# A change to a kernel

A Trainium2 kernel in raw Bass. Each change is traced through the code before it is run; then its result is given, and at the end why.

## The inputs

From the reference program:

~~~python
kernel_name = 'mk_perceiver_d2_seqx_r8_6a43cc'
~~~

The reference program's inputs, by name, type and shape:

~~~text
x: float32 [32, 64, 128]
ctx_1024: float32 [32, 1601, 128]
mask_Bx1xSxS2_if1: int32 [32, 1, 64, 1601]
L0_xattn_Wq: float32 [128, 128]
L0_xattn_Wk: float32 [128, 128]
L0_xattn_Wv: float32 [128, 128]
L0_xattn_gru_wih: float32 [384, 128]
L0_xattn_gru_whh: float32 [384, 128]
L0_xattn_gru_bih: float32 [384]
L0_xattn_gru_bhh: float32 [384]
L0_xattn_slot_norm_w: float32 [128]
L0_xattn_input_norm_w: float32 [128]
L0_attn_q_proj: float32 [128, 32]
L0_attn_k_proj: float32 [128, 32]
L0_ffn_gate_weight: float32 [8, 128]
L0_ffn_ln_gamma: float32 [128]
L0_ffn_ln_beta: float32 [128]
L0_ffn_wi: float32 [8, 128, 512]
L0_ffn_wo: float32 [8, 512, 128]
L0_ffn_conf_w1: float32 [64, 128]
L0_ffn_conf_b1: float32 [64]
L0_ffn_conf_w2: float32 [1, 64]
L0_ffn_conf_b2: float32 [1]
L0_ffn_comp_w: float32 [1, 128]
L0_ffn_comp_b: float32 [1]
L1_xattn_Wq: float32 [128, 128]
L1_xattn_Wk: float32 [128, 128]
L1_xattn_Wv: float32 [128, 128]
L1_xattn_Wo: float32 [128, 128]
L1_xattn_bo: float32 [128]
L1_attn_Wq: float32 [128, 128]
L1_attn_Wk: float32 [128, 128]
L1_attn_Wv: float32 [128, 256]
L1_attn_Wg: float32 [128, 256]
L1_attn_Wo: float32 [256, 128]
L1_attn_g_norm_w: float32 [32]
L1_ffn_gate_w: float32 [128, 8]
L1_ffn_ew1: float32 [8, 128, 256]
L1_ffn_ew2: float32 [8, 128, 256]
L1_ffn_ew3: float32 [8, 256, 128]
L1_ffn_sw1: float32 [128, 256]
L1_ffn_sw2: float32 [128, 256]
L1_ffn_sw3: float32 [256, 128]
~~~

## The kernel

This version passes the check below. Parts that the changes do not touch are left out, as marked.

~~~python
import concourse.bass as bass
from concourse import mybir
from contextlib import ExitStack
fp32 = mybir.dt.float32
bf16 = mybir.dt.bfloat16
i32 = mybir.dt.int32
ALU = mybir.AluOpType
ACT = mybir.ActivationFunctionType
AX = mybir.AxisListType
B, S, D, M = 32, 64, 128, 1601
T = B * S // 128
NC_ = -(-M // 128)
FULL = M // 128
TAIL = M - 128 * FULL
GROUPS = [(c, min(4, FULL - c)) for c in range(0, FULL, 4)]
# ... lines 16 to 25 left out
def bc(ap, n):
    return ap.unsqueeze(2).to_broadcast([ap.shape[0], ap.shape[1], n])
class Memory:
# ... lines 29 to 31 left out
    def sb(self, name, shape, dt=fp32):
        return self.ctx.enter_context(self.nc.sbuf_tensor(f"{self.tag}_{name}", shape, dt))
    def ps(self, name, shape=(128, 512), dt=fp32):
        return self.ctx.enter_context(self.nc.psum_tensor(f"{self.tag}_{name}", list(shape), dt))
# ... lines 36 to 46 left out
HALVES = [slice(0, T // 2), slice(T // 2, T)]
def norm_dve(nc, dve, link, X, XN, work, st, s, eps):
    for h in HALVES:
        link(nc.vector.tensor_reduce(out=st[:, 0, h], in_=X[:, h, :], op=ALU.add, axis=AX.X))
# ... lines 51 to 54 left out
        link(nc.vector.tensor_reduce(out=st[:, 2, h], in_=work[:, h, :], op=ALU.add, axis=AX.X))
# ... lines 56 to 67 left out
def transpose_pe(nc, pe, XN, banks, ident, s):
    for q in range(T // 4):
        pe.wait_ge(s.normed, q // 2 + 1)
        for j in range(4):
            last = nc.tensor.transpose(banks[q][:, 128 * j:128 * j + 128], XN[:, 4 * q + j, :], ident[:, :])
# ... lines 73 to 77 left out
def transpose_out_act(nc, act, XNT, banks, s):
    for q in range(1, T // 4, 2):
        act.wait_ge(s.transposed, q + 1)
        nc.scalar.activation(XNT[:, 512 * q:512 * q + 512], banks[q][:, :], ACT.Copy).then_inc(s.xnt_act, 1)
def norm_block(nc, c, tag, eps=1e-5, x_out=False):
    with ExitStack() as ctx:
        m = Memory(nc, ctx, tag)
        work, st = m.sb("work", [128, T, D]), m.sb("stats", [128, 5, T])
        banks = [m.ps(f"bank{q}") for q in range(T // 4)]
        s, own = NormSems(m), m.sem("dve_own")
        with nc.Block() as block:
# ... lines 89 to 100 left out
            def _(pe):
                transpose_pe(nc, pe, c.XN, banks, c.ident, s)
class Common:
    pass
def setup_stage(nc, c, p):
    with ExitStack() as ctx:
# ... lines 107 to 111 left out
        mq_ps, wc_ps = m.ps("mq"), m.ps("wc")
# ... lines 113 to 116 left out
        with nc.Block() as block:
# ... lines 118 to 126 left out
            def _(pool):
                nc.gpsimd.memset(c.ones[:, :], 1.0)
                nc.gpsimd.memset(c.half[:, :], -0.5)
                nc.gpsimd.memset(c.ident[:, :], 0.0).then_inc(zeroed, 1)
                pool.wait_ge(zeroed, 1)
                nc.gpsimd.affine_select(out=c.ident[:, :], in_=c.ident[:, :], compare_op=ALU.not_equal, fill=1.0,
# ... lines 133 to 151 left out
def slot_attention_stage(nc, c, ctx_dram, ctxT_dram):
    R, L, NB = 3, 4, 2
    TURN = R * L
    STEPS = B // NB * R
    EPS = 1e-6
    with ExitStack() as ctx:
        m = Memory(nc, ctx, "sa")
        pn = [[m.sb(f"pn{l}{b}", [128, NC_, D + 1]) for b in range(NB)] for l in range(L)]
        pT = [[m.sb(f"ctxT{l}{b}", [128, NC_ * 128]) for b in range(NB)] for l in range(L)]
        e = [[m.sb(f"e{l}{b}", [128, NC_, S]) for b in range(NB)] for l in range(L)]
        ms = [[m.sb(f"ms{l}{b}", [128, 3, NC_]) for b in range(NB)] for l in range(L)]
        col = [[m.sb(f"col{l}{b}", [128, 3, NC_]) for b in range(NB)] for l in range(L)]
        sq = [m.sb(f"ctx_sq{b}", [128, NC_, D]) for b in range(NB)]
# ... lines 165 to 170 left out
        Sb = [m.ps(f"scores{b}", [128, 1024]) for b in range(NB)]
        QB, G = m.ps("query"), m.ps("gates")
        U = [m.ps(f"u{k}") for k in range(2)]
        squared, meansq, rstd, normed, slots_in, out_turned, added = (m.sem(n) for n in (
            "ctx_squared", "ctx_meansq", "ctx_rstd", "ctx_norms", "slots_in", "out_turned", "x_added"))
        (sl_sq, q_nat, sl_meansq, sl_rstd, q_scaled, q_turned, q_ready, scored, centred, scaled, exped, slot_sum, weight, attn,
         summed, u_inv, u_scaled, u_turned, u_ready, gates, rz, n_in, n_out, slots) = (m.sem(n) for n in (
            "slots_squared", "q_natural", "slots_meansq", "slots_rstd", "q_scaled", "q_turned", "q_ready", "scored", "centred",
            "scaled", "exped", "slot_sum_inv", "weight", "attn_ready", "u_summed", "u_inv", "u_scaled", "u_turned", "u_ready",
# ... lines 180 to 198 left out
        with nc.Block() as block:
            @block.sync
            def _(sp):
# ... lines 202 to 204 left out
                def load_rows(p, l):
                    for b in range(NB):
                        rows = ctx_dram[NB * p + b, :, :]
                        sp.dma_start(pn[l][b][:, 0:FULL, 0:D], rows[0:128 * FULL, :].rearrange("(c p) d -> p c d", p=128)).then_inc(rows_loaded[l][b], 16)
                        sp.dma_start(pn[l][b][0:TAIL, FULL, 0:D], rows[128 * FULL:M, :]).then_inc(rows_loaded[l][b], 16)
# ... lines 210 to 220 left out
            def _(pool):
                def norms(p, l, b):
                    pool.wait_ge(meansq, turn_of[p, b])
                    nc.gpsimd.tensor_tensor(ms[l][b][:, 2, :], ms[l][b][:, 1, :], c.half[:, 0:NC_], ALU.pow).then_inc(rstd, 1)
                    pool.wait_ge(rstd, turn_of[p, b])
                    nc.gpsimd.tensor_tensor(pn[l][b][:, :, D:D + 1], ms[l][b][:, 1, :].unsqueeze(2), ms[l][b][:, 2, :].unsqueeze(2), ALU.mult).then_inc(normed, 1)
# ... lines 227 to 230 left out
                def scale(s, b):
# ... lines 232 to 234 left out
                    nc.gpsimd.tensor_tensor(e[l][b][:, :, :], e[l][b][:, :, :], bc(ms[l][b][:, 2, :], S), ALU.mult).then_inc(scaled, 1)
                def weigh(s, b):
                    l = s % L
                    pool.wait_ge(slot_sum, NB * s + b + 1)
                    nc.gpsimd.tensor_tensor(col[l][b][:, 2, :], col[l][b][:, 1, :], ms[l][b][:, 2, :], ALU.mult).then_inc(weight, 1)
                    pool.wait_ge(weight, NB * s + b + 1)
                    nc.gpsimd.tensor_tensor(e[l][b][:, :, :], e[l][b][:, :, :], bc(col[l][b][:, 2, :], S), ALU.mult).then_inc(attn, 1)
# ... lines 242 to 245 left out
                for s in range(STEPS):
# ... lines 247 to 250 left out
                    for b in range(NB):
                        weigh(s, b)
# ... lines 253 to 255 left out
            def _(act):
# ... lines 257 to 263 left out
                def scale_q(s):
                    act.wait_ge(sl_rstd, s + 1)
                    nc.scalar.activation(qn[:, :], QB[:, 0:128], ACT.Copy, scale=sc[s % L][:, 1:2]).then_inc(q_scaled, 1)
                def copy_q(s):
                    act.wait_ge(q_turned, s + 1)
                    nc.scalar.activation(qT[s % 2][:, :], QB[:, 0:128], ACT.Copy).then_inc(q_ready, 1)
                def exp(s, b):
                    l = s % L
                    act.wait_ge(scaled, NB * s + b + 1)
                    nc.scalar.activation(e[l][b][:, :, :], e[l][b][:, :, :], ACT.Exp).then_inc(exped, 1)
                def scale_update(t):
                    act.wait_ge(u_inv, t + 1)
                    nc.scalar.activation(un[:, :], U[t % 2][:, 0:D], ACT.Copy, scale=sc[t % L][:, 3:4]).then_inc(u_scaled, 1)
                def copy_update(t):
                    act.wait_ge(u_turned, t + 1)
                    nc.scalar.activation(uT[:, :], U[t % 2][:, 0:128], ACT.Copy).then_inc(u_ready, 1)
# ... lines 280 to 320 left out
            def _(dve):
# ... lines 322 to 328 left out
                def centre(s, b, link):
                    l = s % L
                    view = Sb[b][:, 0:NC_ * S].rearrange("p (c s) -> p c s", s=S)
                    dve.wait_ge(scored, NB * s + b + 1)
                    link(nc.vector.tensor_reduce(out=col[l][b][:, 0, :], in_=view, op=ALU.max, axis=AX.X))
                    nc.vector.tensor_tensor(e[l][b][:, :, :], view, bc(col[l][b][:, 0, :], S), ALU.subtract).then_inc(centred, 1)
                def total(s, b, link):
                    l = s % L
                    dve.wait_ge(exped, NB * s + b + 1)
# ... lines 338 to 363 left out
                for l in range(L):
                    for b in range(NB):
                        nc.vector.memset(pT[l][b][:, M:NC_ * 128], 0.0)
                        last = nc.vector.memset(pn[l][b][:, FULL, 0:D], 0.0)
# ... lines 368 to 398 left out
            def _(pe):
                def score(s, b):
# ... lines 401 to 407 left out
                    for ch in range(NC_):
                        last = nc.tensor.matmul(Sb[b][:, S * ch:S * ch + S], pT[l][b][:, 128 * ch:128 * ch + 128],
                                                qT[s % 2][:, S * b:S * b + S], start=True, stop=True)
                    last.then_inc(scored, 1)
                def sums(s):
# ... lines 413 to 420 left out
                    for ch in range(NC_):
                        h = 128 if ch < FULL else TAIL
                        for b in range(NB):
                            last = nc.tensor.matmul(U[s % 2][S * b:S * b + S, 0:D + 1], e[l][b][0:h, ch, :],
                                                    pn[l][b][0:h, ch, :], start=(ch == 0), stop=(ch == NC_ - 1))
                    last.then_inc(summed, 1)
                def turn_update(t):
                    pe.wait_ge(u_scaled, t + 1)
                    nc.tensor.transpose(U[t % 2][:, 0:128], un[:, :], c.ident[:, :]).then_inc(u_turned, 1)
# ... lines 430 to 438 left out
                def turn_out(t):
                    pe.wait_ge(slots, t + 1)
                    nc.tensor.transpose(U[t % 2][:, 256:384], slots_of(t)[:, :], c.ident[:, :]).then_inc(out_turned, 1)
# ... lines 442 to 446 left out
                def flip_query(s):
                    pe.wait_ge(q_scaled, s + 1)
                    nc.tensor.transpose(QB[:, 0:128], qn[:, :], c.ident[:, :]).then_inc(q_turned, 1)
                query(0)
                flip_query(0)
                for s in range(STEPS + 3):
# ... lines 453 to 463 left out
                    if 1 <= s <= STEPS:
                        sums(s - 1)
# ... lines 466 to 469 left out
def linear_attention_stage(nc, c, p):
    E = 32
    with ExitStack() as ctx:
        m = Memory(nc, ctx, "la")
        wq, wk = m.sb("wq", [128, E]), m.sb("wk", [128, E])
        qe, ke, kv = m.sb("q_expT", [E, T * 128]), m.sb("k_exp", [128, T, E]), m.sb("kv", [E, B, D + 1])
        z = m.sb("z", [128, 2, T])
        bank = [m.ps(f"bank{q}") for q in range(8)]
# ... lines 478 to 482 left out
        with nc.Block() as block:
# ... lines 484 to 488 left out
            def _(pe):
# ... lines 490 to 496 left out
                for b in range(B):
# ... lines 498 to 512 left out
            def _(act):
                act.wait_ge(k_mm, 1)
                nc.scalar.activation(ke[:, :, :], bank[4][:, 0:T * E].rearrange("p (t e) -> p t e", e=E), ACT.Exp).then_inc(k_exp, 1)
                for q in range(4):
                    act.wait_ge(q_mm, q + 1)
                    nc.scalar.activation(qe[:, 512 * q:512 * q + 512], bank[q][0:E, :], ACT.Exp).then_inc(q_exp, 1)
            @block.vector
            def _(dve):
# ... lines 521 to 526 left out
                for n, (t0, k) in enumerate(SETS):
                    dve.wait_ge(num_mm, n + 1)
                    sums = bank[n][:, 0:k * (D + 1)].rearrange("p (t d) -> p t d", d=D + 1)[:, :, D]
                    link(nc.vector.tensor_scalar(z[:, 0, t0:t0 + k], sums, 1e-8, None, ALU.add))
# ... lines 531 to 536 left out
def capacity_moe_stage(nc, c, p):
    X8, I, CAP = 8, 512, 256
    J, SL = I // 128, CAP // 128
    TRASH = X8 * CAP
    with ExitStack() as ctx:
# ... lines 542 to 544 left out
        H = [m.sb(f"hidden{k}", [128, J, CAP]) for k in range(2)]
        gw, ln = m.sb("gateT", [128, X8]), m.sb("ln", [128, 2])
        tokT = m.sb("tokT", [128, T * 128])
        before, rev, offs = m.sb("before", [128, 128]), m.sb("rev", [128, X8]), m.sb("offs", [128, X8])
# ... lines 549 to 553 left out
        bank = [m.ps(f"bank{q}") for q in range(8)]
# ... lines 555 to 557 left out
        loaded, w_loaded, const, zero, zeroed, logit, expd, chose, ranked, routed = (m.sem(n) for n in (
            "loaded", "w_loaded", "const", "zero", "zeroed", "logits", "exp", "chosen", "ranks", "routed"))
        sent, back, turned, dt_out, up, act_out, down, eo, eo_out, got, added, trashed, dve_up = (m.sem(n) for n in (
            "sent", "back", "turned", "dispT", "up", "hidden", "down", "expert_rows", "stored", "gathered", "added", "trashed", "dve_up"))
        with nc.Block() as block:
# ... lines 563 to 580 left out
            def _(pool):
# ... lines 582 to 585 left out
                nc.gpsimd.iota(offs[:, :], pattern=[[CAP, X8]], base=0, channel_multiplier=0, allow_small_or_imprecise_dtypes=True).then_inc(const, 1)
                nc.gpsimd.affine_select(out=before[:, :], in_=c.ones[:, :], compare_op=ALU.is_gt, fill=0.0,
                                        base=0, pattern=[[1, 128]], channel_multiplier=-1).then_inc(const, 1)
# ... lines 589 to 602 left out
            def _(dve):
# ... lines 604 to 611 left out
                dve.wait_ge(const, 2)
# ... lines 613 to 617 left out
                rev_all = rev[:, :].unsqueeze(1).to_broadcast([128, T, X8])
# ... lines 619 to 638 left out
                link(nc.vector.tensor_tensor(src[:, :, :], oh[:, :, :], offs[:, :].unsqueeze(1).to_broadcast([128, T, X8]), ALU.mult))
# ... lines 640 to 648 left out
                for q in range(4):
                    dve.wait_ge(turned, q + 1)
# ... lines 651 to 660 left out
            def _(act):
                norm_act(nc, act, TK, work, s)
                act.wait_ge(chose, 1)
                nc.scalar.activation(w1[:, :, :], w1[:, :, :], ACT.Exp).then_inc(expd, 1)
# ... lines 665 to 672 left out
            def _(pe):
                transpose_pe(nc, pe, TK, bank, c.ident, s)
# ... lines 675 to 680 left out
                nc.tensor.matmul(bank[5][:, 0:128], before[:, :], oh2, start=True, stop=True)
                nc.tensor.matmul(bank[5][:, 128:256], c.ones[:, :], oh2, start=True, stop=True).then_inc(ranked, 1)
                pe.wait_ge(back, 16)
                for q in range(4):
                    for j in range(4):
                        last = nc.tensor.transpose(bank[q][:, 128 * j:128 * j + 128], DS[:, 4 * q + j, :], c.ident[:, :])
                    last.then_inc(turned, 1)
                pe.wait_ge(w_loaded, 32)
                pe.wait_ge(dt_out, 4)
                for e in range(X8):
                    for j in range(J):
                        n = J * e + j
                        if n >= 4:
                            pe.wait_ge(act_out, n - 3)
                        nc.tensor.matmul(bank[n % 4][:, 0:CAP], wi[:, e, 128 * j:128 * j + 128], DT[:, CAP * e:CAP * e + CAP],
                                         start=True, stop=True).then_inc(up, 1)
                    pe.wait_ge(act_out, J * e + J)
                    if e >= 2:
                        pe.wait_ge(eo, e - 1)
                    for k in range(SL):
                        for j in range(J):
                            last = nc.tensor.matmul(bank[6 + e % 2][:, D * k:D * k + D], H[e % 2][:, j, 128 * k:128 * k + 128], wo[:, e, j, :],
                                                    start=(j == 0), stop=(j == J - 1))
                    last.then_inc(down, 1)
def masked_attention_stage(nc, c, p):
    H, DH, MASKED = 16, 8, -1e30
    NP, F = H // 2, 2 * DH
    PARTS_Q, PARTS_K = (0, 0, 1, 1, 0, 2), (0, 1, 0, 1, 2, 0)
# ... lines 709 to 716 stand in the diff
    STACKED = 16 * len(PARTS_K)
    with ExitStack() as ctx:
        m = Memory(nc, ctx, "ma")
        wq, wk, wv, wo, bo = (m.sb(n, [128, 128]) for n in ("wq", "wk", "wv", "wo", "bo"))
        QT = OT = c.XN[:, :, :].rearrange("p t d -> p (t d)")
        cT = [m.sb(f"ctxT{k}", [128, M]) for k in range(2)]
        KP, KR = m.sb("k_parts", [128, 3, M], bf16), m.sb("k_rest", [128, M])
        KF = [m.sb(f"k_stack{k}", [128, NP * M], bf16) for k in range(2)]
        KS = [flat[:, :].rearrange("p (n m) -> p n m", n=NP) for flat in KF]
        QR = m.sb("q_stack", [ROWS, NP, B * S], bf16)
        Q = [m.sb(f"q_blocks{k}", [128, NP, 2 * S], bf16) for k in range(2)]
        V = [m.sb(f"v{k}", [128, NC_, NP, F + 1]) for k in range(2)]
        mraw = m.sb("mask_raw", [128, M], i32)
        mb = [m.sb(f"mask_bias{k}", [128, M], bf16) for k in range(2)]
        masked = [m.sb(f"masked_scores{k}", [128, 512], bf16) for k in range(2)]
        ET = [m.sb(f"eT{k}", [128, 512]) for k in range(NE)]
        mx = m.sb("mx", [128, 4, 4])
        mw = m.sb("max_terms", [128, 4, 4])
# ... lines 735 to 744 stand in the diff
         out_mm, added, mask_loaded, bank_zero) = (m.sem(n) for n in (
            "w_loaded", "const", "q_projected", "q_scaled", "q_rest", "q_split", "q_stacked", "mask_ready", "q_ready", "scored", "maxed",
            "max_ready", "max_rows_mm", "max_rows", "scoredT", "exped", "weighed", "o_read", "o_turned", "o_normed",
            "o_back", "o_done", "projected", "kh_out", "k_out", "k_split", "v_out", "out_projected", "added", "mask_loaded", "bank_zero"))
        pool_own, ones_set = m.sem("pool_own"), m.sem("ones_set")
        ctx_loaded = [m.sem(f"ctx_loaded{k}") for k in range(2)]
        stacked = [m.sem(f"k_stacked{a}") for a in range(2)]
        own = m.sem("dve_own")
        UNITS = 2 * B
        def chunks_at(u, r):
            for back in (1, 2):
                ch = r + 16 * (back - 1) - FIRST
                if 0 <= u - back < UNITS and 0 <= ch < NC_:
                    yield u - back, ch
        def weighed_at(u, r):
            for back in (1, 2):
                if 0 <= u - back < UNITS:
                    for ch in WEIGH_AT.get(r + 16 * (back - 1), ()):
                        yield u - back, ch
        ONES = 1.0 + 0x3F80 / 2 ** 23
        def ones_rows(flat):
            return flat[ROWS:ROWS + 3, :].bitcast(fp32)
# ... lines 767 to 769 left out
            rows = p["mask"][bass.ds(b, 1), :, :].rearrange("a s m -> (a s) m")
            for h in range(2):
                sp.dma_start(mraw[64 * h:64 * h + 64, :], rows).then_inc(mask_loaded, 16)
        with nc.Block() as block:
            @block.sync
            def _(sp):
                for dst, name in ((wq, "WqT1"), (wk, "WkT1"), (wv, "WvT1"), (wo, "WoT1")):
                    sp.dma_start(dst[:, :], p[name]).then_inc(w_loaded, 16)
                sp.dma_start(bo[:, :], p["bo"].partition_broadcast(128)).then_inc(w_loaded, 16)
                load_ctx(sp, 0, 0)
                load_mask(sp, 0)
                load_ctx(sp, 1, 1)
                for t, part in sorted(enumerate(PARTS_Q), key=lambda x: x[1]):
                    sp.wait_ge(q_split, part + 1)
                    for a in range(2):
                        sp.dma_start(QR[t:ROWS:len(PARTS_Q), 4 * a:4 * a + 4, :], Qparts[64 * a:64 * a + 64, part, :]).then_inc(q_stacked, 16)
                sp.wait_ge(w_loaded, 80)
                sp.wait_ge(q_stacked, 192)
            @block.gpsimd
# ... lines 789 to 795 stand in the diff
                fills += [(eye2, S, 1, 64 * h) for h in range(2)]
                for dst, k, step, base in fills:
                    pool.wait_ge(const, n)
                    nc.gpsimd.affine_select(out=dst[:, :], in_=dst[:, :], compare_op=ALU.not_equal, fill=1.0, base=-base,
                                            pattern=[[-step, k]], channel_multiplier=1).then_inc(const, 1)
                    n += 1
                half_rows = DH * len(PARTS_K)
                pool.wait_ge(const, n)
                nc.gpsimd.affine_select(out=blkq[:, :], in_=blkq[:, :], compare_op=ALU.is_gt, fill=0.0, base=1,
                                        pattern=[[-half_rows, 2]], channel_multiplier=1).then_inc(const, 1)
                pool.wait_ge(const, n + 1)
# ... lines 807 to 813 stand in the diff
                pe.wait_ge(w_loaded, 80)
                for q in range(4):
                    nc.tensor.matmul((S1 + S2)[q][:, :], wq[:, :], c.XNT[:, 512 * q:512 * q + 512], start=True, stop=True).then_inc(q_mm, 1)
            @block.scalar
            def _(act):
                for q in range(4):
                    act.wait_ge(q_mm, q + 1)
                    nc.scalar.activation(QT[:, 512 * q:512 * q + 512], (S1 + S2)[q][:, :], ACT.Copy, scale=float(DH) ** -0.5).then_inc(q_out, 1)
                act.wait_ge(q_out, 4)
                nc.scalar.activation(Qparts[:, 0, :], QT[:, :], ACT.Copy).then_inc(q_split, 1)
            @block.vector
            def _(dve):
                nc.vector.memset(OB[:, :], 0.0).then_inc(bank_zero, 1)
                nc.vector.memset(mw[:, :, :], 0.0)
                for k in range(2):
                    nc.vector.memset(V[k][:, :, :, F:F + 1], 1.0)
                dve.wait_ge(q_split, 1)
                nc.vector.tensor_tensor(QT[:, :], QT[:, :], Qparts[:, 0, :], ALU.subtract).then_inc(q_rest, 1)
# ... lines 832 to 836 left out
        with nc.Block() as block:
            @block.sync
            def _(sp):
                def stack(b, k, a):
                    if a == 0:
                        sp.wait_ge(split, b + 1)
                    if b >= 2:
                        sp.wait_ge(scored2, NC_ * (2 * b - 3 + a))
                    for t, part in enumerate(PARTS_K):
                        sp.dma_start(KS[k][t:ROWS:len(PARTS_K), 4 * a:4 * a + 4, :],
# ... lines 847 to 851 left out
                for b in range(B - 1):
                    if b + 2 < B:
# ... lines 854 to 857 left out
                    if b + 2 < B:
# ... lines 859 to 861 left out
            def _(pool):
                def parts(b):
                    pool.wait_ge(k_out, 4 * b + 4)
# ... lines 865 to 867 left out
                def prepare(b, k):
                    if b >= 2:
                        pool.wait_ge(scored2, 2 * NC_ * (b - 1))
                    pool.wait_ge(mask_loaded, 32 * b + 32)
                    nc.gpsimd.tensor_scalar(mb[k][:, :], mraw[:, :], 0, MASKED, ALU.is_equal, ALU.mult).then_inc(mask_ready, 1)
                    q = QR[:, :, bass.ds(64 * b, S)].unsqueeze(2).to_broadcast([ROWS, NP, 2, S])
                    blocks = blkq[0:ROWS, :].unsqueeze(1).unsqueeze(3).to_broadcast([ROWS, NP, 2, S])
                    nc.gpsimd.tensor_tensor(Q[k][0:ROWS, :, :].rearrange("p n (h q) -> p n h q", h=2), q, blocks, ALU.mult).then_inc(q_ready, 1)
                prepare(0, 0)
                parts(0)
                pool.wait_ge(split, 1)
                nc.gpsimd.memset(ones_rows(KF[1]), ONES).then_inc(ones_set, 1)
                pool.wait_ge(ones_set, 1)
                for b in range(1, B):
                    parts(b)
                    prepare(b, b % 2)
            @block.tensor
            def _(pe):
                def project(b, n):
                    k = b % 2
                    if n == 0:
                        pe.wait_ge(ctx_loaded[k], 16 * (b // 2) + 16)
                    if n in (0, 5, 6, 7) and b + n > 0:
                        pe.wait_ge(v_out, 4 * b + max(n - 4, 0))
                    if n in (1, 2, 3, 4):
                        pe.wait_ge(k_out, 4 * b + n)
                    if n < 4:
                        o, w = PIECES[n]
                        nc.tensor.matmul(PB[:, 0:w], wk[:, :], cT[k][:, o:o + w], start=True, stop=True).then_inc(projected, 1)
                        return
                    for ch in range(4 * (n - 4), min(4 * (n - 4) + 4, NC_)):
                        h = 128 if ch < FULL else TAIL
                        last = nc.tensor.matmul(PB[0:h, 128 * (ch % 4):128 * (ch % 4) + 128], cT[k][:, 128 * ch:128 * ch + h], wv[:, :], start=True, stop=True)
                    last.then_inc(projected, 1)
                def score(u, r):
                    b, a, k, n = u // 2, u % 2, u // 2 % 2, 16 * u + r
                    j, (o, w) = r // 4, PIECES[r % 4]
                    if r == 0:
                        if a == 0:
                            pe.wait_ge(q_ready, b + 1)
                        pe.wait_ge(stacked[a], STACKED * (b + 1))
# ... lines 909 to 927 stand in the diff
                    last.then_inc(scored2, 1)
                def weigh(v, ch):
                    kb, av, g, h = v // 2 % 2, v % 2, NC_ * v + ch, 128 if ch < FULL else TAIL
                    if ch == 0 and v > 0:
                        pe.wait_ge(o_read, v)
                    pe.wait_ge(exped, g + 1)
                    for j in range(4):
                        last = nc.tensor.matmul(OB[32 * j:32 * j + F + 1, 128 * av:128 * av + 128], V[kb][0:h, ch, 4 * av + j, :],
                                                ET[g % NE][0:h, 128 * j:128 * j + 128], start=(ch == 0), stop=(ch == NC_ - 1))
                    last.then_inc(weighed, 1)
                def slot(u):
                    b, a = u // 2, u % 2
                    for r in range(16):
                        if u < UNITS:
                            score(u, r)
# ... lines 943 to 963 stand in the diff
                    slot(u)
            @block.vector
            def _(dve):
                def rest(b, n):
                    o, w = PIECES[n]
                    dve.wait_ge(kh_out, 4 * b + n + 1)
                    nc.vector.tensor_tensor(KR[:, o:o + w], PB[:, 0:w], KP[:, 0, o:o + w], ALU.subtract).then_inc(k_out, 1)
                def slot(u, link):
                    b, a, k = u // 2, u % 2, u // 2 % 2
                    if u < UNITS and a == 0:
                        dve.wait_ge(mask_ready, b + 1)
                    for r in range(16):
                        if u < UNITS:
                            o, w = PIECES[r % 4]
                            dve.wait_ge(scored, 16 * u + r + 1)
                            nc.vector.tensor_tensor_reduce(out=masked[r % 2][:, 0:w], in0=S1[r % 2][:, 0:w], in1=mb[k][:, o:o + w],
                                                           scale=1.0, scalar=-3e38, op0=ALU.add, op1=ALU.max,
                                                           accum_out=mx[:, r // 4, r % 4:r % 4 + 1]).then_inc(maxed, 1)
                        if b + 1 < B and a == 0 and r - 1 in K_AT:
# ... lines 983 to 995 stand in the diff
                        nc.vector.tensor_reduce(out=mw[:, :, 0], in_=mx[:, :, :], op=ALU.max, axis=AX.X)
                        link(nc.vector.tensor_reduce(out=mp[:, :, 0], in_=mx[:, :, :], op=ALU.max, axis=AX.X, negate=True))
                        with nc.allow_low_precision(reason="the three parts of the maximum are bf16, their sums fp32"):
                            link(nc.vector.tensor_reduce(out=mp[:, :, 1], in_=mw[:, :, 0:2], op=ALU.add, axis=AX.X, negate=True))
                            nc.vector.tensor_reduce(out=mp[:, :, 2], in_=mw[:, :, 0:3], op=ALU.add, axis=AX.X, negate=True).then_inc(max_ready, 1)
                for n in range(4):
                    rest(0, n)
                link = Chain(dve, own)
                for u in range(UNITS + 2):
                    slot(u, link)
            @block.scalar
            def _(act):
                def high(b, n):
                    if n == 0 and b > 0:
                        for a in range(2):
                            act.wait_ge(stacked[a], STACKED * b)
                    act.wait_ge(projected, 8 * b + n + 1)
                    o, w = PIECES[n]
                    nc.scalar.activation(KP[:, 0, o:o + w], PB[:, 0:w], ACT.Copy).then_inc(kh_out, 1)
                def values(b, n):
                    if n == 0 and b >= 2:
                        act.wait_ge(weighed, 2 * NC_ * (b - 1))
                    act.wait_ge(projected, 8 * b + 5 + n)
                    w, h = (4, 128) if n < 3 else (1, TAIL)
                    nc.scalar.activation(V[b % 2][0:h, 4 * n:4 * n + w, :, 0:F],
                                         PB[0:h, 0:128 * w].rearrange("p (c n f) -> p c n f", c=w, f=F), ACT.Copy).then_inc(v_out, 1)
# ... lines 1022 to 1028 stand in the diff
                    nc.scalar.activation(Osb[:, x:x + 128], OB[:, x:x + 128], ACT.Copy).then_inc(o_read, 1)
                def exponentials(v, ch):
                    g, h = NC_ * v + ch, 128 if ch < FULL else TAIL
# ... lines 1032 to 1038 stand in the diff
                        if b + 1 < B and a == 0 and r in K_AT:
                            high(b + 1, K_AT.index(r))
                        if b + 1 < B and a == 1 and r in V_AT:
                            values(b + 1, V_AT.index(r))
                        if 1 <= u <= UNITS and r == TURN_ROWS:
                            rows(u - 1)
                        if u >= 2 and r == SUMS_AT:
                            sums(u - 2)
                        for v, ch in chunks_at(u, r):
                            exponentials(v, ch)
                for n in range(4):
                    high(0, n)
                for n in range(4):
                    values(0, n)
                for u in range(UNITS + 2):
                    slot(u)
        with nc.Block() as block:
            @block.tensor
            def _(pe):
                for t in range(T):
                    last = nc.tensor.matmul((S1 + S2)[t // 4][:, 128 * (t % 4):128 * (t % 4) + 128], OT[:, 128 * t:128 * t + 128], wo[:, :], start=True, stop=True)
# ... lines 1060 to 1062 left out
            def _(dve):
                nc.vector.tensor_tensor(c.X[:, :, :], c.X[:, :, :], bo[:, :].unsqueeze(1).to_broadcast([128, T, D]), ALU.add).then_inc(added, 1)
                dve.wait_ge(added, 1)
                for q in range(4):
                    dve.wait_ge(out_mm, q + 1)
                    nc.vector.tensor_tensor(c.X[:, 4 * q:4 * q + 4, :], (S1 + S2)[q][:, :].rearrange("p (t d) -> p t d", d=D), c.X[:, 4 * q:4 * q + 4, :], ALU.add).then_inc(added, 1)
def retention_stage(nc, c, p):
    NH, DQ, DV = 8, 16, 32
    HH, NG = 2, 4
    with ExitStack() as ctx:
# ... lines 1073 to 1075 left out
        cosT, sinT, gcol, head = m.sb("cos", [128, S]), m.sb("sin", [128, S]), m.sb("gcol", [128, 1]), m.sb("head", [128, HH])
# ... lines 1077 to 1079 left out
        V, G, P = m.sb("v", [128, T, 256]), m.sb("gate", [128, T, 256]), m.sb("weights", [128, T, 512])
        O, ms = V, m.sb("ms", [128, 3, T * NH])
        big_half = m.sb("big_half", [128, T * NH])
        OT = P[:, :, :].rearrange("p t n -> p (t n)")[:, 0:2 * T * 128].rearrange("p (j n) -> p j n", j=2)
        bank = [m.ps(f"bank{q}") for q in range(8)]
        (loaded, qk_mm, roped, blocked, vg_mm, v_out, g_act, g_out, s_mm, p_out, o_mm, o_sq, o_ms, o_rs, o_done, t_mm, t_act, y_mm, added, own, half_set) = (
            m.sem(n) for n in ("loaded", "qk_projected", "roped", "q_blocked", "vg_projected", "v_out", "gate_tanh", "gate_out", "scored", "decayed",
                               "o_summed", "o_squared", "o_meansq", "o_rstd", "o_done", "turned", "turned_out", "y_projected", "added", "dve_own", "half_set"))
        loads = [(w[n], p[n]) for n in w] + [(wv, p["rWv"]), (wg, p["rWg"]), (cosT, p["cosT"]), (sinT, p["sinT"]), (gcol, p["gcol"]),
                                             (head, p["head"]), (decay, p["decay"])]
        with nc.Block() as block:
# ... lines 1091 to 1105 left out
            def _(dve):
                link = Chain(dve, own)
                cs, sn = (v[:, :].unsqueeze(1).to_broadcast([128, 8, S]) for v in (cosT, sinT))
                for q in range(4):
                    for k, dst in enumerate((qr, kr)):
                        straight, swapped = (bank[4 * (q % 2) + 2 * k + x][:, :].rearrange("p (b s) -> p b s", s=S) for x in range(2))
                        dve.wait_ge(qk_mm, 4 * q + 2 * k + 2)
                        nc.vector.tensor_tensor(tmp[0][:, :].rearrange("p (b s) -> p b s", s=S), straight, cs, ALU.mult)
                        link(nc.vector.tensor_tensor(tmp[1][:, :].rearrange("p (b s) -> p b s", s=S), swapped, sn, ALU.mult))
# ... lines 1115 to 1120 left out
            def _(act):
                for q in range(4):
                    act.wait_ge(roped, 2 * q + 1)
                    for hh in range(HH):
                        nc.scalar.activation(QB[:, hh, 512 * q:512 * q + 512], qr[:, 512 * q:512 * q + 512], ACT.Copy, scale=head[:, hh:hh + 1]).then_inc(blocked, 1)
        with nc.Block() as block:
# ... lines 1127 to 1136 left out
            def _(act):
                for n in range(T // 2):
                    act.wait_ge(vg_mm, 2 * n + 1)
                    nc.scalar.activation(V[:, 2 * n:2 * n + 2, :], bank[n % 4][:, :].rearrange("p (t d) -> p t d", t=2), ACT.Copy).then_inc(v_out, 1)
# ... lines 1141 to 1148 left out
        with nc.Block() as block:
# ... lines 1150 to 1163 left out
            def _(dve):
                for r in range(4):
                    for g in range(NG):
                        dve.wait_ge(s_mm, NG * r + g + 1)
                        dec = decay[:, 128 * g:128 * g + 128].unsqueeze(1).to_broadcast([128, 4, 128])
                        nc.vector.tensor_tensor(P[:, 4 * r:4 * r + 4, 128 * g:128 * g + 128], bank[4 * (r % 2) + g][:, :].rearrange("p (t n) -> p t n", t=4),
                                                dec, ALU.mult).then_inc(p_out, 1)
        with nc.Block() as block:
# ... lines 1172 to 1189 left out
            def _(pool):
                for n in range(4):
                    pool.wait_ge(o_ms, n + 1)
                    part = slice(4 * NH * n, 4 * NH * n + 4 * NH)
                    nc.gpsimd.tensor_tensor(ms[:, 2, part], ms[:, 1, part], big_half[:, part], ALU.pow).then_inc(o_rs, 1)
            @block.vector
            def _(dve):
# ... lines 1197 to 1199 left out
                for n in range(4):
                    part = slice(4 * NH * n, 4 * NH * n + 4 * NH)
# ... lines 1202 to 1205 left out
                for n in range(T // 2):
# ... lines 1207 to 1210 left out
                    nc.vector.tensor_tensor(o2, o2, G[:, 2 * n:2 * n + 2, :].rearrange("p t d -> p (t d)"), ALU.mult).then_inc(o_done, 1)
        with nc.Block() as block:
            @block.tensor
            def _(pe):
                for n in range(T // 2):
# ... lines 1216 to 1218 left out
                    for t in range(4 * q, 4 * q + 4):
                        last = nc.tensor.transpose(bank[n % 4][:, 128 * (t % 4):128 * (t % 4) + 128], O[:, t, 128 * j:128 * j + 128], c.ident[:, :])
                    last.then_inc(t_mm, 1)
                for q in range(4):
                    pe.wait_ge(t_act, 2 * q + 2)
                    for t in range(4 * q, 4 * q + 4):
                        for j in range(2):
                            last = nc.tensor.matmul(bank[4 + q][:, 128 * (t % 4):128 * (t % 4) + 128], OT[:, j, 128 * t:128 * t + 128], wo[:, j, :], start=(j == 0), stop=(j == 1))
                    last.then_inc(y_mm, 1)
            @block.scalar
            def _(act):
                for n in range(T // 2):
                    j, q = n % 2, n // 2
                    act.wait_ge(t_mm, n + 1)
                    nc.scalar.activation(OT[:, j, 512 * q:512 * q + 512], bank[n % 4][:, :], ACT.Copy).then_inc(t_act, 1)
# ... lines 1234 to 1239 left out
def top2_moe_stage(nc, c, p):
    X8, H = 8, 256
    J, Q = H // 128, 4
    N = X8 + 1
    with ExitStack() as ctx:
# ... lines 1245 to 1252 left out
        bank = [m.ps(f"bank{q}") for q in range(8)]
        g_loaded, w_loaded, rev_set, logit, expd, shifted, weighed, up, silu, gated, down, added, own = (m.sem(n) for n in (
            "g_loaded", "w_loaded", "rev_set", "logits", "exp", "shifted", "weighed", "up", "silu", "gated", "down", "added", "dve_own"))
        with nc.Block() as block:
# ... lines 1257 to 1269 left out
            def _(pe):
# ... lines 1271 to 1274 left out
                def rise(e, q):
                    for j in range(J):
                        n = (e * Q + q) * J + j
# ... lines 1278 to 1282 left out
                def fall(e, q):
                    n = e * Q + q
# ... lines 1285 to 1295 left out
                before = None
                for e in range(N):
                    for q in range(Q):
                        rise(e, q)
                        if before:
                            fall(*before)
                        before = (e, q)
                fall(*before)
            @block.scalar
            def _(act):
                act.wait_ge(shifted, 1)
                nc.scalar.activation(col[:, 3, :], col[:, 2, :], ACT.Exp).then_inc(expd, 1)
                for n in range(N * Q * J):
# ... lines 1309 to 1313 left out
            def _(dve):
                link = Chain(dve, own)
                rev_all = rev[:, :].unsqueeze(1).to_broadcast([128, T, X8])
# ... lines 1317 to 1339 left out
                def gate(e, q):
                    for j in range(J):
                        n = (e * Q + q) * J + j
                        dve.wait_ge(silu, n + 1)
                        nc.vector.tensor_tensor(G[(n // J) % 3][:, j, :], bank[2 * (n % 3) + 1][:, :], SIL[n % 3][:, :], ALU.mult).then_inc(gated, 1)
                def collect(e, q):
                    n = e * Q + q
# ... lines 1347 to 1353 left out
                before = []
                for e in range(N):
                    for q in range(Q):
                        gate(e, q)
                        before.append((e, q))
                        if len(before) > 2:
                            collect(*before.pop(0))
                for b in before:
# ... lines 1362 to 1371 left out
def perceiver(nc, p, out):
    with ExitStack() as ctx:
# ... lines 1374 to 1376 left out
        c.ident, c.ones, c.half = m.sb("ident", [128, 128]), m.sb("ones", [128, 128]), m.sb("minus_half", [128, 16])
# ... lines 1378 to 1392 left out
def rotary_tables(np):
    NH, DQ = 8, 16
    inv = 1.0 / 10000.0 ** (np.arange(0, DQ, 2, dtype=np.float32) / DQ)
    ang = (np.arange(S, dtype=np.float32)[None, :] * inv.astype(np.float32)[:, None]).astype(np.float32)
# ... lines 1397 to 1400 left out
    diff = np.arange(S)[None, :] - np.arange(S)[:, None]
    dec = np.where(diff[:, None, :] >= 0, np.exp2(diff[:, None, :] * s[None, :, None]), 0.0).reshape(S, NH * S)
# ... lines 1403 to 1408 left out
def kernel(**inputs):
# ... lines 1410 to 1414 left out
    laid = {
# ... lines 1416 to 1424 left out
        "ctxT": a["ctx_1024"].transpose(0, 2, 1), "mask": a["mask_Bx1xSxS2_if1"].reshape(B, S, M),
# ... lines 1426 to 1439 left out
    out = nc.dram_tensor("out", (B, S, D), fp32, kind="ExternalOutput").ap()
# ... lines 1441 to 1443 left out
~~~

## The check

Each version is built for the chip and then run in the instruction-level simulator with its race detector on. The run must end, and the outputs must be finite and agree with the reference within bounds. A version can fail by a data race, a semaphore race, a deadlock, NaN or inf, wrong values, a read of memory that it has not written, or a refusal by the build. The simulator fills memory that was never written with NaN and refuses most reads of bytes that still belong to an earlier tile.

## Change 1, to the kernel above

~~~diff
--- before.py
+++ after.py
@@ -709,8 +709,10 @@
     ROWS = F * len(PARTS_Q)
     PIECES = [(512 * w, min(512, M - 512 * w)) for w in range(4)]
     K_AT, V_AT = (0, 3, 6, 9), (7, 9, 11, 13)
-    TURN_ROWS, FIRST = 3, 6
-    WEIGH_AT = {FIRST + 5: (0, 1, 2, 3), FIRST + 9: (4, 5, 6, 7), FIRST + 14: (8, 9, 10, 11, 12)}
+    TURN_ROWS, FIRST = 4, 6
+    WEIGH_AT = {FIRST + 4: (0, 1, 2), FIRST + 8: (3, 4, 5, 6), FIRST + 14: (7, 8, 9, 10, 11, 12)}
+    MASKS_AT = {TURN_ROWS: 0, FIRST + 4: 1, FIRST + 8: 2}
+    PER_UNIT = NC_ + 1
     SUMS_AT = FIRST + 14 - 16 + 1
     OUT1, OUT2 = 8, 12
     NE = 8
@@ -735,10 +737,11 @@
         mp = mw[:, :, :].rearrange("p j t -> p (j t)").bitcast(bf16).rearrange("p (j t h) -> p j t h", j=4, h=2)[:, :, 1:4, 1]
         Osb, On, rden, acc = m.sb("sums_sb", [128, 256]), m.sb("out_norm", [128, 128]), m.sb("rden", [128, NP]), m.sb("acc", [128, S])
         blk2, blkq, eye2 = m.sb("blk2", [128, 2]), m.sb("blkq", [128, 2]), m.sb("eye2", [128, S])
-        identb, eyes = m.sb("identb", [128, 128], bf16), m.sb("eyes", [128, 8, S], bf16)
+        identb, eyes, upper_eyes = m.sb("identb", [128, 128], bf16), m.sb("eyes", [128, 8, S], bf16), m.sb("upper_eyes", [128, 8, S], bf16)
         S1 = [m.ps(f"scores{w}") for w in range(2)]
-        S2 = [m.ps(f"scoresT{w}") for w in range(3)]
-        OB, PB, MB = m.ps("sums"), m.ps("proj"), m.ps("misc")
+        S2 = [m.ps(f"scoresT{w}") for w in range(4)]
+        OB, PB = m.ps("sums"), m.ps("proj")
+        OT1, OT2 = OB[:, 256:512], OB[:, 256:384]
         Qparts = KF[1][:, 0:3 * B * S].rearrange("p (t q) -> p t q", t=3)
         (w_loaded, const, q_mm, q_out, q_rest, q_split, q_stacked, mask_ready, q_ready, scored, maxed, max_ready, rows_mm, rows_ready,
          scored2, exped, weighed, o_read, o_turned, o_normed, o_back, o_done, projected, kh_out, k_out, split, v_out,
@@ -789,7 +792,7 @@
             def _(pool):
                 nc.gpsimd.memset(blk2[:, :], 0.0)
                 nc.gpsimd.memset(blkq[:, :], 1.0)
-                nc.gpsimd.memset(eyes[:, :, :], 0.0)
+                nc.gpsimd.memset(upper_eyes[:, :, :], 0.0)
                 nc.gpsimd.memset(eye2[:, :], 0.0).then_inc(const, 1)
                 n = 1
                 fills = [(blk2, 2, 8, r + F * h) for h in range(NP) for r in range(DH)]
@@ -807,7 +810,8 @@
                 nc.gpsimd.affine_select(out=blkq[:, :], in_=blkq[:, :], compare_op=ALU.is_gt, fill=0.0, base=half_rows,
                                         pattern=[[half_rows, 2]], channel_multiplier=-1).then_inc(const, 1)
                 pool.wait_ge(const, n + 2)
-                nc.gpsimd.tensor_copy(eyes[0:S, :, :], eye2[0:S, :].unsqueeze(1).to_broadcast([S, 8, S])).then_inc(const, 1)
+                nc.gpsimd.tensor_copy(upper_eyes[0:S, :, :], eye2[0:S, :].unsqueeze(1).to_broadcast([S, 8, S])).then_inc(const, 1)
+                nc.gpsimd.tensor_copy(eyes[:, :, :], eye2[:, :].unsqueeze(1).to_broadcast([128, 8, S])).then_inc(const, 1)
                 nc.gpsimd.tensor_copy(identb[:, :], c.ident[:, :]).then_inc(const, 1)
             @block.tensor
             def _(pe):
@@ -909,19 +913,32 @@
                     if n >= 2:
                         pe.wait_ge(maxed, n - 1)
                     nc.tensor.matmul(S1[r % 2][:, 0:w], Q[k][0:ROWS, 4 * a + j, :], KS[k][0:ROWS, 4 * a + j, o:o + w], start=True, stop=True).then_inc(scored, 1)
+                def bank_of(v, entry):
+                    before = PER_UNIT * v + entry - 4
+                    if before >= 0 and before % PER_UNIT == 0:
+                        pe.wait_ge(rows_ready, before // PER_UNIT + 1)
+                    elif before >= 0:
+                        pe.wait_ge(exped, NC_ * (before // PER_UNIT) + before % PER_UNIT)
+                    return S2[(PER_UNIT * v + entry) % 4]
                 def max_rows(v):
                     pe.wait_ge(max_ready, v + 1)
+                    out = bank_of(v, 0)
                     for j in range(4):
-                        last = nc.tensor.matmul(MB[ROWS:ROWS + 3, 128 * j:128 * j + 128], mp[:, j, :], identb[:, :], start=True, stop=True)
+                        last = nc.tensor.matmul(out[ROWS:ROWS + 3, 128 * j:128 * j + 128], mp[:, j, :], identb[:, :], start=True, stop=True)
                     last.then_inc(rows_mm, 1)
+                def masks(v, n):
+                    kb = v // 2 % 2
+                    for ch in range(4 * n, 4 * n + 4):
+                        h = slice(64 * (ch % 2), 64 * (ch % 2) + 64)
+                        nc.tensor.matmul(bank_of(v, 1 + ch)[:, :], mb[kb][h, 128 * ch:128 * ch + 128], eyes[h, :, :].rearrange("p n q -> p (n q)"),
+                                         start=True, stop=False)
                 def score_turned(v, ch):
-                    kb, av, g, h = v // 2 % 2, v % 2, NC_ * v + ch, 128 if ch < FULL else TAIL
+                    kb, av, h = v // 2 % 2, v % 2, 128 if ch < FULL else TAIL
                     if ch == 0:
                         pe.wait_ge(rows_ready, v + 1)
-                    if g >= 3:
-                        pe.wait_ge(exped, g - 2)
-                    out = S2[g % 3]
-                    nc.tensor.matmul(out[0:h, :], mb[kb][:, 128 * ch:128 * ch + h], eyes[:, :, :].rearrange("p n q -> p (n q)"), start=True, stop=False)
+                    out = S2[(PER_UNIT * v + 1 + ch) % 4]
+                    if ch == FULL:
+                        nc.tensor.matmul(bank_of(v, 1 + ch)[0:h, :], mb[kb][:, 128 * ch:128 * ch + h], upper_eyes[:, :, :].rearrange("p n q -> p (n q)"), start=True, stop=False)
                     for j in range(4):
                         last = nc.tensor.matmul(out[0:h, 128 * j:128 * j + 128], KS[kb][0:ROWS + 3, 4 * av + j, 128 * ch:128 * ch + h],
                                                 Q[kb][0:ROWS + 3, 4 * av + j, :], start=False, stop=(j == 3))
@@ -943,21 +960,23 @@
                         if b + 1 < B and r in (K_AT, V_AT)[a]:
                             project(b + 1, 4 * a + (K_AT, V_AT)[a].index(r))
                         if 1 <= u <= UNITS and r == TURN_ROWS:
-                            if a == 0 and b >= 2:
-                                pe.wait_ge(o_done, b - 1)
                             max_rows(u - 1)
+                        for v, ch in weighed_at(u, r):
+                            weigh(v, ch)
+                        if 1 <= u <= UNITS and r in MASKS_AT:
+                            masks(u - 1, MASKS_AT[r])
                         for v, ch in chunks_at(u, r):
                             score_turned(v, ch)
-                        for v, ch in weighed_at(u, r):
-                            weigh(v, ch)
                         if a == 1 and b >= 1 and r == OUT1:
                             pe.wait_ge(o_read, 2 * b)
+                            if b >= 2:
+                                pe.wait_ge(o_done, b - 1)
                             for x in range(2):
-                                last = nc.tensor.transpose(MB[:, 128 * x:128 * x + 128], Osb[:, 128 * x:128 * x + 128], c.ident[:, :])
+                                last = nc.tensor.transpose(OT1[:, 128 * x:128 * x + 128], Osb[:, 128 * x:128 * x + 128], c.ident[:, :])
                             last.then_inc(o_turned, 1)
                         if a == 1 and b >= 1 and r == OUT2:
                             pe.wait_ge(o_normed, b)
-                            nc.tensor.transpose(MB[:, 256:384], On[:, :], c.ident[:, :]).then_inc(o_back, 1)
+                            nc.tensor.transpose(OT2[:, :], On[:, :], c.ident[:, :]).then_inc(o_back, 1)
                 for n in range(8):
                     project(0, n)
                 for u in range(UNITS + 2):
@@ -983,13 +1002,13 @@
                             rest(b + 1, K_AT.index(r - 1))
                         if a == 1 and b >= 1 and r == OUT1:
                             dve.wait_ge(o_turned, b)
-                            turned = MB[:, 0:256].rearrange("p (n f) -> p n f", f=32)
+                            turned = OT1.rearrange("p (n f) -> p n f", f=32)
                             link(nc.vector.reciprocal(rden[:, :], turned[:, :, F]))
                             nc.vector.tensor_tensor(On[:, :].rearrange("p (n f) -> p n f", f=F), turned[:, :, 0:F], bc(rden[:, :], F), ALU.mult).then_inc(o_normed, 1)
                         if a == 1 and b >= 1 and r == OUT2:
                             dve.wait_ge(o_back, b)
-                            link(nc.vector.tensor_scalar(acc[:, :], MB[:, 256:256 + S], blk2[:, 0:1], None, ALU.mult))
-                            nc.vector.scalar_tensor_tensor(out=OT[:, S * (b - 1):S * b], in0=MB[:, 256 + S:256 + 2 * S], scalar=blk2[:, 1:2], in1=acc[:, :],
+                            link(nc.vector.tensor_scalar(acc[:, :], OT2[:, 0:S], blk2[:, 0:1], None, ALU.mult))
+                            nc.vector.scalar_tensor_tensor(out=OT[:, S * (b - 1):S * b], in0=OT2[:, S:2 * S], scalar=blk2[:, 1:2], in1=acc[:, :],
                                                            op0=ALU.mult, op1=ALU.add).then_inc(o_done, 1)
                     if u < UNITS:
                         dve.wait_ge(maxed, 16 * u + 16)
@@ -1022,7 +1041,7 @@
                 def rows(v):
                     kb, av = v // 2 % 2, v % 2
                     act.wait_ge(rows_mm, v + 1)
-                    nc.scalar.activation(Q[kb][ROWS:ROWS + 3, 4 * av:4 * av + 4, :], MB[ROWS:ROWS + 3, :].rearrange("p (n q) -> p n q", n=4), ACT.Copy).then_inc(rows_ready, 1)
+                    nc.scalar.activation(Q[kb][ROWS:ROWS + 3, 4 * av:4 * av + 4, :], S2[PER_UNIT * v % 4][ROWS:ROWS + 3, :].rearrange("p (n q) -> p n q", n=4), ACT.Copy).then_inc(rows_ready, 1)
                 def sums(v):
                     x = 128 * (v % 2)
                     act.wait_ge(weighed, NC_ * (v + 1))
@@ -1032,7 +1051,7 @@
                     if g >= NE:
                         act.wait_ge(weighed, g - NE + 1)
                     act.wait_ge(scored2, g + 1)
-                    nc.scalar.activation(ET[g % NE][0:h, :], S2[g % 3][0:h, :], ACT.Exp).then_inc(exped, 1)
+                    nc.scalar.activation(ET[g % NE][0:h, :], S2[(PER_UNIT * v + 1 + ch) % 4][0:h, :], ACT.Exp).then_inc(exped, 1)
                 def slot(u):
                     b, a = u // 2, u % 2
                     for r in range(16):
~~~

### Trace

**Step 1. Inventory, in diff order.**
- Constants: TURN_ROWS 3→4; WEIGH_AT becomes {10: 0-2, 14: 3-6, 20: 7-12}; MASKS_AT = {4:0, 10:1, 14:2}; PER_UNIT = 14. SUMS_AT stays 5.
- Allocation: `upper_eyes` is added; S2 grows from 3 to 4 banks; MB goes; OT1 and OT2 are columns 256:512 and 256:384 of OB.
- Pool setup: `upper_eyes` is zeroed and its upper half filled; `eyes` is filled on 128 rows.
- PE: `bank_of`, `max_rows` into an S2 bank, new `masks`, and `score_turned` using a mask matmul only for chunk 12.
- PE slot: weigh moves ahead of masks and scores; the `o_done` wait moves to OUT1; the transposes go to OB.
- DVE reads OT1 and OT2. ACT `rows` and `exponentials` read the new ring banks.

**Step 2. PSUM space.** S1 has 2 banks, S2 has 4, OB and PB one each: 8 of 8. `upper_eyes` costs 8·64·2 = 1024 bytes per partition; the full SBUF sum cannot be formed because several allocations are left out.

**Step 3. New constants.** `upper_eyes` has its memset before the first `const` increment, then a copy of rows 0:64. `eyes` rows 0:128 come wholly from `eye2`, whose fills precede `pool.wait_ge(const, n + 2)`. Does anything count `const` exactly? One more increment follows the same chain, and no printed wait names a total past it. Consumers sit in the next Block.

**Step 4. Mask arithmetic.** `masks(v, n)` uses rows h = 0:64 or 64:128 of both `mb` and `eyes`, so start partitions agree (0 or 64). mraw holds the mask twice, so either half gives the same bias. Chunk 12 has h = 65 and uses all 128 rows with `upper_eyes` zero below, which counts each mask once. Values agree.

**Step 5. The ring of four.** For v = 0: entry 0 is bank 0, masks(0,0) takes entries 1-4, so entry 4 gives `before` = 0 and waits for `rows_ready` ≥ 1. ACT's `rows(0)` waits for `rows_mm` ≥ 1, already incremented by `max_rows` just ahead, so there is no cycle. masks(0,1) at r=10 takes entries 5-8 and needs `exped` up to 4; chunk 3 was scored at r=9. masks(0,2) at r=14 needs `exped` 8; chunk 7 was scored at r=13. Chunk 12 needs `exped` 9. For v = 1: entry 0 is 14, `before` = 10, hence `exped` ≥ 10; entries 1-3 need 11, 12, 13, scored at r=0-2 of that slot. `bank_of` orders each reuse behind its ACT reader.

**Step 6. Can ACT stall through ET?** Chunk g waits for `weighed` ≥ g−7. Chunk 8 of v=0 (scored at r=14) needs 1; weigh 0-2 ran at r=10. Chunk 12 at r=2 of the next slot needs 5; chunks 3-6 were weighed at r=14. For v=1, chunk 7 (g=20, r=13) needs 13, completed at r=4. Each wait is met by earlier PE work.

**Step 7. Open mask groups.** Does anything hit a bank between `masks` and its chunk's scores? Four consecutive entries use four different banks, and the next start in a bank waits for `exped` of its chunk. The group then ends with `start=False` matmuls over the same quadrants. No intruder.

**Step 8. The transposes in OB.** Take u = 3 (b = 1, a = 1). At r=4 weigh finishes v = 1; at r=5 ACT reads it; at r=8 OUT1 waits for `o_read` ≥ 2 and transposes to columns 256:512. No weigh group is open then.

At r=10, `weighed_at(3, 10)` yields v = 2, chunks 0, 1, 2. Chunk 0 has `start=True`, chunks 1 and 2 accumulate in columns 0:128 of OB, in quadrants 0 to 3 (`OB[32 * j:...]`). The group stays open.

At r=12: `nc.tensor.transpose(OT2[:, :], On[:, :], c.ident[:, :])` writes OB columns 256:384 on all 128 partitions. At r=14, chunk 3 follows with `start=False`.

**Step 9. Do disjoint columns save the sum?** The Trainium skill's PSUM page states that a `first_mm` write clears the has_written bits of the whole 2 KiB bank in every quadrant it writes, whichever columns it names, and that a later matmul without the flag overwrites where the bit is clear. A transpose is a matmul writing a fresh result, and its call passes no flag; taking it as a starting write, the bits of columns 0:128 in all four quadrants go to 0. Chunk 3 then replaces the sum of chunks 0-2; chunks 4-12 add. Both numerator and the denominator column F lose 384 of 1601 keys. The ratio stays finite but is an attention over fewer keys.

PE order is fixed: r=10, r=12, r=14. This recurs for b = 1 to 31, always for even v (heads of a = 0). At b = 32 (u = 65), v = 64 is out of range and no group is open. Formerly the transposes went to MB, so OB held only weigh groups.

**Step 10. Bank conflicts in OB.** After OUT1, DVE reads OT1 in `reciprocal` and `tensor_tensor`. Is the r=10 weigh behind those reads? It waits for `o_read` and `exped`; `score(3, 10)` waits for `maxed` ≥ 57, the r=8 reduction, which DVE issues before the reciprocal. `o_normed` is awaited only at r=12. So PE writes and DVE reads of one bank and quadrant are unordered, though their bytes differ. Likewise DVE's OT2 reads against the r=14 weigh, where `maxed` ≥ 61 covers only the r=12 reduction. The PSUM page counts same bank and quadrant as a collision when the accesses coincide. Whether these coincide depends on timing.

**Step 11. OT1 reuse.** OUT2 overwrites part of OT1 after `o_normed`, and the next OUT1 waits for `o_done` ≥ b−1. Data there is ordered.

**Step 12. Weighing.** The ring and mask split hold. Two faults share OB: the cleared accumulation, which follows from PE program order on every schedule, and the PE/DVE bank overlap, which depends on timing and on the detector working by bank rather than by bytes. The certain one ranks first. The forecast is finite wrong values, with a bank race the main alternative.

Verdict before the run: it gives wrong values (chance of passing: 12 in 100).

### Result

The version failed with a data race.

~~~text
PsumBankConflict: PSUM bank conflict (core 0): PE WRITE(ma_sums) and the earlier DVE READ(ma_sums) both use PSUM bank 6, partitions 0-31, and nothing orders them: the earlier instruction is DVE instruction #1253 and engine PE is only synchronized with DVE instructions through #1252.
Prior Instruction I-22954 : DVE Reciprocal wait:S[ma_o_turned]>=1 out=[dt.float32@ma_rden_set:[[8, 128], [1, 8]]] in=[dt.float32@ma_sums_set+272:[[512, 128], [32, 8]]]  update:S[ma_dve_own]++1
Current Instruction I-10492 :  PE Matmult wait:S[ma_exped]>=27 out=[dt.float32@ma_sums_set:[[512, 17], [1, 128]]] in=[dt.float32@ma_eT2_set:[[512, 128], [1, 128]], dt.float32@ma_v1_set:[[1768, 128], [1, 17]]] start_tensor_calc=True stop_tensor_calc=False tile_size=(128, 32) tile_position=(0, 0) 
~~~

## Trying a fix

Step 10 found this race: DVE #1253, waiting for `ma_o_turned` ≥ 1, is the `reciprocal`; PE's `ma_exped` ≥ 27 marks `weigh(2, 0)`. The repair fits both transposes between the `sums` read and r=10, then waits for `o_done`; this also cures step 9's cleared bits.

~~~diff
--- before.py
+++ after.py
@@ -715,5 +715,5 @@
     PER_UNIT = NC_ + 1
     SUMS_AT = FIRST + 14 - 16 + 1
-    OUT1, OUT2 = 8, 12
+    OUT1, OUT2 = 6, 8
     NE = 8
     STACKED = 16 * len(PARTS_K)
@@ -948,4 +948,6 @@
                     if ch == 0 and v > 0:
                         pe.wait_ge(o_read, v)
+                    if ch == 0 and v > 1:
+                        pe.wait_ge(o_done, v // 2)
                     pe.wait_ge(exped, g + 1)
                     for j in range(4):
~~~

The group of v = u−2 ends at r=4 and ACT reads it at r=5. OUT1 and OUT2 then precede `weigh(2b, 0)` at r=10, whose `o_done` ≥ b covers every DVE read of OB. DVE reaches that increment after reduction 8, already scored, so no cycle appears. No space is added. The remaining risk is a hidden fault in the new row-tiled `masks` groups or left-out lines. Chance of passing: 85 in 100.

The patched version passed the check.

The pass confirms the bank conflict gone and outputs within bounds; the patched version was not run on a chip. It cures the fault; no run tested either hunk alone. Step 9's cure rests on the code: no `weigh` group is open at r=6 or 8. The new wait alone would deadlock, with OUT2 still at r=12. Given up is the overlap of DVE's OB reads with `weigh`. For odd v the wait repeats one already met.

## Why change 1 failed

The deciding rule is the message's: one bank, the same partitions and nothing ordering the accesses, whatever the columns. Before change 1 the transposes had `MB`, apart from `weigh`. The Trainium skill's PSUM page says that a PE write and a VectorE read in one bank and quadrant at once raise `PSUM_COLLISION` and can corrupt data, so a chip is exposed whenever they overlap.

The trace in hindsight. Step 10 found the very pair, with the right count (`maxed` ≥ 57). Its close, "Whether these coincide depends on timing", holds for the chip but does not decide this check, and step 12's ranking went wrong. The ranking left open whether the detector works by bank or by bytes, and treated the bank overlap as dependent on timing. The message reports a missing order and names no overlap in time or bytes. No wait in the printed code makes that order, so the conflict does not hang on the schedule. It is also met at r = 10, before the r = 12 transpose of step 9 and long before outputs are compared.

Step 9's cleared written-bits were not reached by the failing run. The transpose's flag is not printed, so step 12 went too far in calling that fault certain, but the bank-wide clearing makes the loss of chunks 0-2 likely. Step 10's second pair, the OT2 reads against the r = 14 `weigh`, was not reached either; the patch's `o_done` wait before chunk 0 orders it too.

To carry over. When a change puts a second use into a PSUM bank, find for each access by one engine the wait, chain of waits or all-engine barrier that puts it after the other engine's last access to that bank and quadrant, whatever the columns. Where nothing orders a PE write and a DVE read, as here, this check fails, and that is to be ranked ahead of wrong values seen only in the output.
